# Edge stage: a new order of the per-batch work on the Vector and Tensor engines

A Trainium2 kernel in raw Bass, reviewed for correctness before it was run.

## The reference

~~~python
import numpy as np
import jax
import jax.numpy as jnp
def _softmax(x, axis=-1):
    return jax.nn.softmax(x, axis=axis)
def _gelu(x):
    return jax.nn.gelu(x, approximate=True)
def _silu(x):
    return jax.nn.silu(x)
def _sigmoid(x):
    return jax.nn.sigmoid(x)
def _layernorm(x, axis=-1, eps=1e-05):
    m = jnp.mean(x, axis=axis, keepdims=True)
    v = jnp.var(x, axis=axis, keepdims=True)
    return (x - m) / jnp.sqrt(v + eps)
def _scatter_add(tgt, idx, src, axis=0):
    return tgt.at[idx].add(src)
def _segment_sum(src, seg, n):
    return jax.ops.segment_sum(src, seg, n)
kernel_name = 'mk_gnn_preln_d1_gnn_r8_7d2c9c'
def setup_inputs(seed: int=0):
    np.random.seed(seed)
    _w = jnp.asarray
    def _rec_inputs():
        import jax
        import jax.numpy as jnp
        _gk = jax.random.key(seed)
        x = -0.000202 + 1 * jax.random.normal(jax.random.fold_in(_gk, 1), (6250, 128), jnp.float32)
        src = jax.random.randint(jax.random.fold_in(_gk, 2), (100000,), 0, 6250, jnp.int32)
        dst = jnp.minimum((6250 * jax.random.uniform(jax.random.fold_in(_gk, 3), (100000,)) ** 2.0).astype(jnp.int32), 49999)
        _o = jnp.argsort(dst, stable=True)
        src = src[_o]
        dst = dst[_o]
        edge_type_8 = jax.random.randint(jax.random.fold_in(_gk, 12), (100000,), 0, 8, jnp.int32)
        node_type_8 = jax.random.randint(jax.random.fold_in(_gk, 13), (6250,), 0, 8, jnp.int32)
        return (x, src, dst, edge_type_8, node_type_8)
    x, src, dst, edge_type_8, node_type_8 = _rec_inputs()
    def _L0_gnn_setup():
        import jax, jax.numpy as jnp
        import numpy as np
        N = 6250
        E = 50000
        HID = 128
        H = 8
        HS = HID // H
        TN = 8
        R = 8
        L = 2
        OUT = 128
        EPS = 1e-05
        SQRT_D = float(np.sqrt(HS))
        def typed_linear(x, types, W):
            out = jnp.zeros((x.shape[0], W.shape[-1]), x.dtype)
            for t in range(W.shape[0]):
                out = out + jnp.where((types == t)[:, None], x @ W[t], 0.0)
            return out
        def rel_apply(h, etype, W):
            out = jnp.zeros_like(h)
            for r in range(W.shape[1]):
                out = out + jnp.where((etype == r)[:, None, None], jnp.einsum('ehi,hio->eho', h, W[:, r]), 0.0)
            return out
        def gt_layer(x, src, dst, ntype, etype, Wk, Wq, Wv, Wa, pri, Watt, Wmsg, skip, g, b):
            n = x.shape[0]
            k = typed_linear(x, ntype, Wk).reshape(n, H, HS)
            q = typed_linear(x, ntype, Wq).reshape(n, H, HS)
            v = typed_linear(x, ntype, Wv).reshape(n, H, HS)
            k_j, q_i, v_j = (k[src], q[dst], v[src])
            kw = rel_apply(k_j, etype, Watt)
            a = (kw * q_i).sum(-1) * pri[:, etype].T / SQRT_D
            amax = jax.ops.segment_max(a, dst, num_segments=n)
            ex = jnp.exp(a - amax[dst])
            den = jax.ops.segment_sum(ex, dst, num_segments=n)
            alpha = ex / (den[dst] + 1e-16)
            m = rel_apply(v_j, etype, Wmsg)
            agg = jax.ops.segment_sum(alpha[..., None] * m, dst, num_segments=n)
            out = jax.nn.silu(typed_linear(agg.reshape(n, HID), ntype, Wa))
            al = jax.nn.sigmoid(skip[ntype])[:, None]
            out = out * al + x * (1.0 - al)
            mu = out.mean(-1, keepdims=True)
            var = ((out - mu) ** 2).mean(-1, keepdims=True)
            return (out - mu) / jnp.sqrt(var + EPS) * g + b
        key = jax.random.key(seed)
        ks = jax.random.split(key, 12)
        s = 1.0 / np.sqrt(HID)
        sh = 1.0 / np.sqrt(HS)
        return {'x': jax.random.normal(ks[0], (N, HID), jnp.float32), 'edge_index': jax.random.randint(ks[1], (2, E), 0, N, dtype=jnp.int32), 'ntype': jax.random.randint(ks[2], (N,), 0, TN, dtype=jnp.int32), 'etype': jax.random.randint(ks[3], (E,), 0, R, dtype=jnp.int32), 'Wk': jax.random.normal(ks[4], (L, TN, HID, HID), jnp.float32) * s, 'Wq': jax.random.normal(ks[5], (L, TN, HID, HID), jnp.float32) * s, 'Wv': jax.random.normal(ks[6], (L, TN, HID, HID), jnp.float32) * s, 'Wa': jax.random.normal(ks[7], (L, TN, HID, HID), jnp.float32) * s, 'pri': jnp.ones((L, H, R), jnp.float32), 'Watt': jax.random.normal(ks[8], (L, H, R, HS, HS), jnp.float32) * sh, 'Wmsg': jax.random.normal(ks[9], (L, H, R, HS, HS), jnp.float32) * sh, 'skip': jnp.ones((L, TN), jnp.float32), 'ln_g': jnp.ones((L, HID), jnp.float32), 'ln_b': jnp.zeros((L, HID), jnp.float32), 'Wff': jax.random.normal(ks[10], (HID, OUT), jnp.float32) * s, 'bff': jnp.zeros((OUT,), jnp.float32)}
    _L0_gnn_all = _L0_gnn_setup()
    _L0_gnn_in = {k: v for k, v in _L0_gnn_all.items() if k in ('Wk', 'Wq', 'Wv', 'Wa', 'pri', 'Watt', 'Wmsg', 'skip', 'ln_g', 'ln_b', 'Wff', 'bff')}
    del _L0_gnn_all
    return {'x': x, 'src': src, 'dst': dst, 'edge_type_8': edge_type_8, 'node_type_8': node_type_8, 'L0_gnn_Wk': _L0_gnn_in['Wk'], 'L0_gnn_Wq': _L0_gnn_in['Wq'], 'L0_gnn_Wv': _L0_gnn_in['Wv'], 'L0_gnn_Wa': _L0_gnn_in['Wa'], 'L0_gnn_pri': _L0_gnn_in['pri'], 'L0_gnn_Watt': _L0_gnn_in['Watt'], 'L0_gnn_Wmsg': _L0_gnn_in['Wmsg'], 'L0_gnn_skip': _L0_gnn_in['skip'], 'L0_gnn_ln_g': _L0_gnn_in['ln_g'], 'L0_gnn_ln_b': _L0_gnn_in['ln_b'], 'L0_gnn_Wff': _L0_gnn_in['Wff'], 'L0_gnn_bff': _L0_gnn_in['bff']}
def reference(x, src, dst, edge_type_8, node_type_8, L0_gnn_Wk, L0_gnn_Wq, L0_gnn_Wv, L0_gnn_Wa, L0_gnn_pri, L0_gnn_Watt, L0_gnn_Wmsg, L0_gnn_skip, L0_gnn_ln_g, L0_gnn_ln_b, L0_gnn_Wff, L0_gnn_bff):
    import jax
    import jax.numpy as jnp
    def _L0_gnn_ref(x, edge_index, ntype, etype, Wk, Wq, Wv, Wa, pri, Watt, Wmsg, skip, ln_g, ln_b, Wff, bff):
        import jax, jax.numpy as jnp
        import numpy as np
        N = 6250
        E = 50000
        HID = 128
        H = 8
        HS = HID // H
        TN = 8
        R = 8
        L = 2
        OUT = 128
        EPS = 1e-05
        SQRT_D = float(np.sqrt(HS))
        def typed_linear(x, types, W):
            out = jnp.zeros((x.shape[0], W.shape[-1]), x.dtype)
            for t in range(W.shape[0]):
                out = out + jnp.where((types == t)[:, None], x @ W[t], 0.0)
            return out
        def rel_apply(h, etype, W):
            out = jnp.zeros_like(h)
            for r in range(W.shape[1]):
                out = out + jnp.where((etype == r)[:, None, None], jnp.einsum('ehi,hio->eho', h, W[:, r]), 0.0)
            return out
        def gt_layer(x, src, dst, ntype, etype, Wk, Wq, Wv, Wa, pri, Watt, Wmsg, skip, g, b):
            n = x.shape[0]
            k = typed_linear(x, ntype, Wk).reshape(n, H, HS)
            q = typed_linear(x, ntype, Wq).reshape(n, H, HS)
            v = typed_linear(x, ntype, Wv).reshape(n, H, HS)
            k_j, q_i, v_j = (k[src], q[dst], v[src])
            kw = rel_apply(k_j, etype, Watt)
            a = (kw * q_i).sum(-1) * pri[:, etype].T / SQRT_D
            amax = jax.ops.segment_max(a, dst, num_segments=n)
            ex = jnp.exp(a - amax[dst])
            den = jax.ops.segment_sum(ex, dst, num_segments=n)
            alpha = ex / (den[dst] + 1e-16)
            m = rel_apply(v_j, etype, Wmsg)
            agg = jax.ops.segment_sum(alpha[..., None] * m, dst, num_segments=n)
            out = jax.nn.silu(typed_linear(agg.reshape(n, HID), ntype, Wa))
            al = jax.nn.sigmoid(skip[ntype])[:, None]
            out = out * al + x * (1.0 - al)
            mu = out.mean(-1, keepdims=True)
            var = ((out - mu) ** 2).mean(-1, keepdims=True)
            return (out - mu) / jnp.sqrt(var + EPS) * g + b
        src, dst = (edge_index[0], edge_index[1])
        emb = x
        for l in range(L):
            emb = gt_layer(emb, src, dst, ntype, etype, Wk[l], Wq[l], Wv[l], Wa[l], pri[l], Watt[l], Wmsg[l], skip[l], ln_g[l], ln_b[l])
        return emb @ Wff + bff
    edge_index = jnp.stack([src, dst])
    h = jnp.maximum(_layernorm(x, axis=-1), 0.0)
    x = x + _L0_gnn_ref(h, edge_index, node_type_8, edge_type_8, L0_gnn_Wk, L0_gnn_Wq, L0_gnn_Wv, L0_gnn_Wa, L0_gnn_pri, L0_gnn_Watt, L0_gnn_Wmsg, L0_gnn_skip, L0_gnn_ln_g, L0_gnn_ln_b, L0_gnn_Wff, L0_gnn_bff)
    return x
_drawn_inputs = setup_inputs
def setup_inputs(seed=0):
    import zlib
    import numpy as np
    out = dict(_drawn_inputs(seed))
    spreads = {'L0_gnn_pri': (1.0, 0.2),
     'L0_gnn_skip': (1.0, 0.2),
     'L0_gnn_ln_g': (1.0, 0.2),
     'L0_gnn_ln_b': (0.0, 0.1),
     'L0_gnn_bff': (0.0, 0.1)}
    factors = {}
    for name, (base, spread) in spreads.items():
        noise = np.random.default_rng([zlib.crc32(name.encode()), seed]).standard_normal(out[name].shape)
        drawn = base * np.exp(spread * noise) if base else spread * noise
        out[name] = jnp.asarray(drawn.astype(out[name].dtype))
    for name, factor in factors.items():
        out[name] = (out[name] * factor).astype(out[name].dtype)
    return out
~~~

## The kernel before

This version passed the check below.

Parts that the change does not touch are left out, as marked.

~~~python
import concourse.bass as bass
from concourse import mybir
from contextlib import ExitStack
F32 = mybir.dt.float32
BF16 = mybir.dt.bfloat16
I32 = mybir.dt.int32
ALU = mybir.AluOpType
ACT = mybir.ActivationFunctionType
AX = mybir.AxisListType
P = 128
N = 6250
E = 100000
D = 128
H = 8
HS = D // H
TN = 8
R = 8
L = 2
NT = 50
NP = NT * P
TT = N // P + TN
AWAY = 1e6
G = 14
GH = G * H
B = 56
U = 3
T = B * G
EP = T * P
Q = 112
K7 = T // Q
W = K7 * P
NB = 16
BIG = 1e30
EPS = 1e-5
NOWHERE = 200
# ... lines 36 to 44 left out
def constants(nc, sb, sem, weights):
# ... lines 46 to 63 left out
    with nc.sbuf_tensor("iota_i", [P, P], I32) as iota_i, nc.Block() as block:
# ... lines 65 to 101 left out
def edge_lists(nc, c, sem, x, ntype, dst, src, etype, edge_dst, edge_key, unsorted, tab, scratch, weights):
    full = E // W
    rest = E - full * W
    EVEN = 96
    s = Signals(sem, "lists")
    with ExitStack() as st:
        sb = lambda n, sh, d=F32: st.enter_context(nc.sbuf_tensor(n, sh, d))
        pb = lambda n, sh: st.enter_context(nc.psum_tensor(n, sh, F32))
# ... lines 110 to 270 left out
def edge_sort(nc, c, sem, edge_dst, edge_key, unsorted, slots):
    s = Signals(sem, "sort")
    C1, C2 = 10, 6
    with ExitStack() as st:
        sb = lambda n, sh, d=F32: st.enter_context(nc.sbuf_tensor(f"s_{n}", sh, d))
# ... lines 276 to 281 left out
        ps = st.enter_context(nc.psum_tensor("s_ps", [P, P], F32))
        ps1 = st.enter_context(nc.psum_tensor("s_ps1", [P, 1], F32))
# ... lines 284 to 394 left out
def edge_tables(nc, c, sem, x, edge_dst, edge_key, tab, scratch):
    s = Signals(sem, "tables")
    with ExitStack() as st:
        sb = lambda n, sh, d=F32: st.enter_context(nc.sbuf_tensor(n, sh, d))
# ... lines 399 to 406 left out
        HOTS = 4
        ROUNDS = B // HOTS
        AHEAD = 10
# ... lines 410 to 412 left out
        zero_rank = sb("e_zero_rank", [P, G], BF16)
        has, pre, tot, run, num, cf = (sb(f"e_{n}", [P, NT]) for n in ("has", "pre", "tot", "run", "num", "cf"))
        n_i = sb("e_n_i", [P, NT], I32)
        slot, slot_i = sb("e_slot", [P, NT]), sb("e_slot_i", [P, NT], I32)
# ... lines 417 to 419 left out
        ps_t = [st.enter_context(nc.psum_tensor(f"e_ps_t{u}", [P, K7 + 1, P], F32)) for u in range(2)]
        ps_h = st.enter_context(nc.psum_tensor("e_ps_h", [P, NT], F32))
        ps_s = st.enter_context(nc.psum_tensor("e_ps_s", [P, 256], F32))
        ps_slot = st.enter_context(nc.psum_tensor("e_ps_slot", [P, 512], F32))
        LOADS = 2
        TL = TT // LOADS
        x_in = [s[f"x_in{n}"] for n in range(LOADS)]
        tiles_of = lambda a: a.rearrange("p (q k) -> p k q", k=K7)
        with nc.Block() as block:
            @block.sync
            def _(sp):
# ... lines 431 to 435 left out
                with nc.allow_non_contiguous_dma(reason="a few words, once"):
                    sp.dma_start(w0_d[:, 0:K7], w0_i[0:Q:2, :]).then_inc(s["stored"], 16)
                    sp.dma_start(w0_d[:, K7:G], w0_i[1:Q:2, :]).then_inc(s["stored"], 16)
                    sp.dma_start(w0_d[:, G:NB], w0_i[0:Q:2, 0:NB - G]).then_inc(s["stored"], 16)
                sp.dma_start(scratch["new"].rearrange("(p w) -> p w", w=K7), new_f[:, :]).then_inc(s["stored"], 16)
                sp.dma_start(scratch["pas"].rearrange("(p w) -> p w", w=K7), pas_f[:, :]).then_inc(s["stored"], 16)
                sp.wait_ge(s["rank16"], 1)
# ... lines 443 to 446 left out
                sp.dma_start(tab["w0"][:, :], scratch["w0"].rearrange("(p w) -> p w", p=1)).then_inc(s["rows_in"], 16)
                for to, of in ((tab["new"], scratch["new"]), (tab["pass"], scratch["pas"])):
                    sp.dma_start(to[:, :], of.rearrange("(p w) -> p w", p=1).to_broadcast([H, T])).then_inc(s["rows_in"], 16)
                rank_d = scratch["rank16"][0:EP].rearrange("(b g o e) -> g o b e", g=G, e=P, o=1)
# ... lines 451 to 460 left out
            def _(dve):
# ... lines 462 to 510 left out
                dve.wait_ge(s["counted"], B + 1)
                then(v.tensor_scalar(has[:, :], ps_h[:, :], 1.0, None, ALU.min))
                dve.wait_ge(s["filled"], 2)
                did(v.tensor_copy(num[:, :], n_i[:, :]))
# ... lines 515 to 522 left out
                then(v.tensor_tensor(pre[:, :], pre[:, :], cf[:, :], ALU.subtract))
                then(v.tensor_tensor(pre[:, :], pre[:, :], has[:, :], ALU.mult))
                then(v.tensor_tensor(slot[:, :], cf[:, :], pre[:, :], ALU.add))
                then(v.tensor_copy(slot_i[:, :], slot[:, :]))
# ... lines 527 to 549 left out
            def _(pe):
# ... lines 551 to 573 left out
                pe.wait_ge(s["dv"], 18)
                t.matmul(ps_s[:, 64:64 + NT], c["before"][:, :], has[:, :], start=True, stop=True)
                t.matmul(ps_s[:, 128:128 + NT], c["ones"][:, :], has[:, :], start=True, stop=True).then_inc(s["pe"], 1)
                pe.wait_ge(s["slots"], 2)
                for i in range(NT):
# ... lines 579 to 595 left out
FLAG_STEPS = (10, 20, 30, 40)
def node_stage(nc, c, s, own, spent, l, tab, scratch, acc, weights, out):
    first, last = l == 0, l == L
    KV, NQ, AG = 3, 3, 8
    ABOUT = 4
    GROUPS = -(-NT // ABOUT)
    HALF_R = R * 2 * HS
# ... lines 603 to 607 left out
    with ExitStack() as st:
        sb = lambda n, sh, d=F32: st.enter_context(nc.sbuf_tensor(f"n{l}_{n}", sh, d))
        pb = lambda n, sh: st.enter_context(nc.psum_tensor(f"n{l}_{n}", sh, F32))
# ... lines 611 to 975 left out
                        gather(i + 9 + AG)
                    if real(i):
                        if last:
                            put_out(i)
                        else:
                            put_kv(i)
                    if real(i + 1) and not last:
                        put_q(i + 1)
                over(step)
                for u in range(NQ):
                    pool.wait_ge(q_put[u], count(q_put, u, len(range(u, TT, NQ))))
                if not last:
                    for u in range(KV):
                        pool.wait_ge(kv_put[u], count(kv_put, u, len(range(u, TT, KV))))
FOUR = 4
BANKS = 3
EDGE_TILES = -(-E // P)
SIZES = (G,) * (B - 1) + (EDGE_TILES - (B - 1) * G,)
BATCHES = len(SIZES)
FIRST = tuple(sum(SIZES[:b]) for b in range(BATCHES + 1))
FOURS = tuple(tuple(range(g, min(g + FOUR, n)) for g in range(0, n, FOUR)) for n in SIZES)
GROUP = tuple(sum(len(fours) for fours in FOURS[:b]) for b in range(BATCHES + 1))
UNTIL = tuple(FIRST[b] + four[-1] + 1 for b in range(BATCHES) for four in FOURS[b])
def edge_stage(nc, c, s, rows_in, spent, l, tab, scratch, acc, weights):
    q_in = [s[f"q_in{u}"] for u in range(2)]
    ranks_in = [s[f"ranks_in{u}"] for u in range(2)]
    EARLY = 8
    with ExitStack() as st:
        sb = lambda n, sh, d=F32: st.enter_context(nc.sbuf_tensor(f"g{l}_{n}", sh, d))
        pb = lambda n, sh: st.enter_context(nc.psum_tensor(f"g{l}_{n}", sh, F32))
        rows = [sb(f"rows{j}", [P, G, 2 * D]) for j in range(U)]
        qw = [sb(f"qw{u}", [P, G, D]) for u in range(2)]
        rank_row = sb("rank_row", [P, G * P], BF16)
        hot_t = [sb(f"hot_t{u}", [P, G, P]) for u in range(2)]
        hot = [sb(f"hot{u}", [P, G, P]) for u in range(2)]
        score = sb("score", [P, G, H])
        top, shifted, exp_t, total, alpha = (sb(n, [GH, P]) for n in ("top", "shifted", "exp_t", "total", "alpha"))
        ends = sb("ends", [GH, 4, G])
        tops, sums_of = sb("tops", [H, T + 1]), sb("sums_of", [H, T + 1])
        before, joint, coeff, add = (sb(n, [H, G]) for n in ("before", "joint", "coeff", "add"))
        below, grown, part, share = (sb(n, [H, 2, G]) for n in ("below", "grown", "part", "share"))
        whole = sb("whole", [H, G])
        same = sb("same", [GH, P + 1], BF16)
        scale = [sb(f"scale{u}", [P, 2, G]) for u in range(2)]
        gained = [sb(f"gained{u}", [P, FOUR]) for u in range(BANKS)]
        ps_q = [pb(f"ps_q{u}", [P, FOUR, D]) for u in range(BANKS)]
        ps_sum = [pb(f"ps_sum{u}", [P, FOUR, P]) for u in range(BANKS)]
        ps_a, ps_b = pb("ps_a", [P, 512]), pb("ps_b", [P, 512])
        score_t, ends_ps = ps_a[0:GH, 0:P], ps_a[0:H, P:P + 4 * G]
        fwd, upto, number_ps = ps_a[0:GH, 2 * P:3 * P], ps_a[0:GH, 3 * P:4 * P], ps_a[:, 2 * P - 1:2 * P]
        inverse = fwd
        alpha_ps, scale_ps, row_ps = ps_b[:, 0:GH], ps_b[:, P:P + 2 * G], ps_b[:, 2 * P:3 * P]
        first_top, last_top, first_sum, last_sum = (ends_ps[:, n * G:(n + 1) * G] for n in range(4))
        def over(body, more):
            for b in range(BATCHES + more):
                body(b)
        def in_flight(b):
            return tuple(b - n if 0 <= b - n < BATCHES else None for n in range(3))
        def loaded(b, late):
            return 16 * sum(max(n - EARLY, 0) if late else min(n, EARLY) for n in SIZES[b % U:b + 1:U])
        def windows(engine, regs, b, g):
            if g == 0:
                at, n = FIRST[b] // G * NB, SIZES[b]
                engine.reg_load(regs[0:n], tab["w0"][0:1, at:at + n])
            return engine.snap(regs[g], min_val=0, max_val=N)
        with nc.Block(no_gpsimd_drain=True) as block:
            @block.sync
            def _(sp):
                spent.clear(sp)
                regs = [sp.alloc_register(f"sp_window{l}_{k}") for k in range(G)]
                def ranks(b):
                    of = scratch["rank16"][FIRST[b] * P:FIRST[b + 1] * P].rearrange("(o w) -> o w", o=1)
                    sp.dma_start(rank_row[:, 0:SIZES[b] * P], of.to_broadcast([P, SIZES[b] * P])).then_inc(ranks_in[b % 2], 16)
                def batch(b):
                    if b >= 2:
                        sp.wait_ge(s["spread"], GROUP[b - 1])
                    for g in range(SIZES[b]):
                        w = windows(sp, regs, b, g)
                        sp.dma_start(qw[b % 2][:, g, :], scratch["q"][bass.ds(w, P), :]).then_inc(q_in[b % 2], 16)
                    if b + 1 < BATCHES:
                        sp.wait_ge(s["hot_t"], b + 1)
                        ranks(b + 1)
                ranks(0)
                load_linears(sp, c, weights, l + 1)
                over(batch, 0)
                sp.wait_ge(c["w_in"], 16 * (3 + 4 * min(l + 1, L - 1) + (l + 1) // L))
            @block.gpsimd
            def _(pool):
                g_ = nc.gpsimd
                def batch(b):
                    for g in range(SIZES[b]):
                        if g % FOUR == 0 and b >= U:
                            pool.wait_ge(s["sums"], GROUP[b - U] + g // FOUR + 1)
                        at = FIRST[b] + g
                        g_.indirect_dma_start(out=rows[b % U][:, g, :], out_offset=None, in_=scratch["kv"][:, :],
                                              in_offset=bass.IndirectOffsetOnAxis(ap=tab["key"][:, at:at + 1], axis=0)).then_inc(rows_in[2 * (b % U) + (g >= EARLY)], 16)
                over(batch, 0)
            @block.vector
            def _(dve):
                v = nc.vector
                def one_hot(b):
                    n = SIZES[b]
                    dve.wait_ge(ranks_in[b % 2], 16 * (b // 2 + 1))
                    if b >= 2:
                        dve.wait_ge(s["spread"], GROUP[b - 1])
                    v.tensor_tensor(hot_t[b % 2][:, 0:n, :].rearrange("p g e -> p (g e)"), rank_row[:, 0:n * P], number_ps.to_broadcast([P, n * P]),
                                    ALU.is_equal).then_inc(s["hot_t"], 1)
                def one_hot_by_edge(b):
                    at, n = FIRST[b], SIZES[b]
                    if b >= 1:
                        dve.wait_ge(s["scale_sb"], b)
                    if b >= 2:
                        dve.wait_ge(s["sums"], GROUP[b - 1])
                    v.tensor_tensor(hot[b % 2][:, 0:n, :], tab["rank"][:, at:at + n].rearrange("p (g o) -> p g o", o=1).to_broadcast([P, n, P]),
                                    row_ps.rearrange("p (o r) -> p o r", o=1).to_broadcast([P, n, P]), ALU.is_equal).then_inc(s["hot"], 1)
                def products(b, k):
                    four = FOURS[b][k]
                    if k == 0:
                        dve.wait_ge(rows_in[2 * (b % U)], loaded(b, False))
                    if k * FOUR == EARLY:
                        dve.wait_ge(rows_in[2 * (b % U) + 1], loaded(b, True))
                    half = rows[b % U][:, four[0]:four[-1] + 1, 0:D]
                    dve.wait_ge(s["spread"], GROUP[b] + k + 1)
                    v.tensor_tensor(half, half, ps_q[(GROUP[b] + k) % BANKS][:, 0:len(four), :], ALU.mult).then_inc(s["prod"], 1)
                def scores(b):
                    n = SIZES[b]
                    dve.wait_ge(s["prod"], GROUP[b + 1])
                    v.reduce_sum(score[:, 0:n, :], rows[b % U][:, 0:n, 0:D].rearrange("p g (h d) -> p g h d", h=H),
                                 axis=AX.X).then_inc(s["score"], 1)
                def of_tiles(a, rows_):
                    return c["tile_mask"][0:rows_, :].rearrange("p (o g) -> p o g", o=1).to_broadcast([rows_, 2, G]), \
                        a[0:rows_, 0:P:P - 1].rearrange("p (a o) -> p a o", o=1).to_broadcast([rows_, 2, G])
                def own_maxima(b):
                    m = SIZES[b] * H
                    dve.wait_ge(s["score_t"], b + 1)
                    v.tensor_tensor_scan(fwd[0:m, :], tab["seam"][0:m, b, 0:P], score_t[0:m, :], -BIG, ALU.add, ALU.max).then_inc(s["chain"], 1)
                    dve.wait_ge(s["chain"], b * CHAIN + 1)
                    v.tensor_tensor_scan(top[0:m, ::-1], tab["seam"][0:m, b, 1:P + 1][:, ::-1], fwd[0:m, ::-1], -BIG, ALU.add, ALU.max).then_inc(s["chain"], 1)
                    dve.wait_ge(s["chain"], b * CHAIN + 2)
                    v.tensor_tensor(shifted[0:m, :], score_t[0:m, :], top[0:m, :], ALU.subtract).then_inc(s["shifted"], 1)
                    mask, two = of_tiles(top, m)
                    v.tensor_tensor(ends[0:m, 0:2, :], mask, two, ALU.mult).then_inc(s["ends"], 1)
                def own_shares(b):
                    m = SIZES[b] * H
                    dve.wait_ge(s["exp_t"], b + 1)
                    dve.wait_ge(s["flags"], b + 1)
                    v.tensor_tensor_scan(upto[0:m, :], same[0:m, 0:P], exp_t[0:m, :], 0.0, ALU.mult, ALU.add).then_inc(s["chain"], 1)
                    dve.wait_ge(s["chain"], b * CHAIN + 3)
                    v.tensor_tensor_scan(total[0:m, ::-1], tab["seam"][0:m, b, 1:P + 1][:, ::-1], upto[0:m, ::-1], -BIG, ALU.add, ALU.max).then_inc(s["chain"], 1)
                    dve.wait_ge(s["chain"], b * CHAIN + 4)
                    mask, two = of_tiles(total, m)
                    v.tensor_tensor(ends[0:m, 2:4, :], mask, two, ALU.mult).then_inc(s["ends"], 1)
                    v.reciprocal(inverse[0:m, :], total[0:m, :]).then_inc(s["chain"], 1)
                    dve.wait_ge(s["chain"], b * CHAIN + 5)
                    v.tensor_tensor(alpha[0:m, :], exp_t[0:m, :], inverse[0:m, :], ALU.mult).then_inc(s["alpha"], 1)
                def joined_tops(b):
                    at, n = FIRST[b], SIZES[b]
                    dve.wait_ge(s["ends_ps"], b + 1)
                    v.tensor_tensor_scan(tops[:, at + 1:at + 1 + n], tab["pass"][:, at:at + n], last_top[:, 0:n],
                                         tops[:, at:at + 1], ALU.add, ALU.max).then_inc(s["chain"], 1)
                    dve.wait_ge(s["chain"], b * CHAIN + 6)
                    v.tensor_tensor(before[:, 0:n], tops[:, at:at + n], tab["new"][:, at:at + n], ALU.add).then_inc(s["chain"], 1)
                    dve.wait_ge(s["chain"], b * CHAIN + 7)
                    v.tensor_tensor(joint[:, 0:n], before[:, 0:n], first_top[:, 0:n], ALU.max).then_inc(s["chain"], 1)
                    dve.wait_ge(s["chain"], b * CHAIN + 8)
                    v.tensor_tensor(below[:, 1, 0:n], first_top[:, 0:n], joint[:, 0:n], ALU.subtract).then_inc(s["below"], 1)
                    v.tensor_tensor(below[:, 0, 0:n], before[:, 0:n], joint[:, 0:n], ALU.subtract).then_inc(s["below"], 1)
                def joined_sums(b):
                    at, n = FIRST[b], SIZES[b]
                    dve.wait_ge(s["grown"], b + 1)
                    v.scalar_tensor_tensor(out=coeff[:, 0:n], in0=tab["pass"][:, at:at + n], scalar=0.0, in1=grown[:, 0, 0:n], op0=ALU.is_equal, op1=ALU.mult).then_inc(s["chain"], 1)
                    v.scalar_tensor_tensor(out=add[:, 0:n], in0=tab["pass"][:, at:at + n], scalar=0.0, in1=grown[:, 1, 0:n], op0=ALU.is_lt, op1=ALU.max).then_inc(s["chain"], 1)
                    v.tensor_tensor(part[:, 1, 0:n], grown[:, 1, 0:n], first_sum[:, 0:n], ALU.mult).then_inc(s["chain"], 1)
                    dve.wait_ge(s["chain"], b * CHAIN + 10)
                    v.tensor_tensor(add[:, 0:n], add[:, 0:n], last_sum[:, 0:n], ALU.mult).then_inc(s["chain"], 1)
                    dve.wait_ge(s["chain"], b * CHAIN + 12)
                    v.tensor_tensor_scan(sums_of[:, at + 1:at + 1 + n], coeff[:, 0:n], add[:, 0:n], sums_of[:, at:at + 1],
                                         ALU.mult, ALU.add).then_inc(s["chain"], 1)
                    dve.wait_ge(s["chain"], b * CHAIN + 13)
                    v.tensor_tensor(part[:, 0, 0:n], grown[:, 0, 0:n], sums_of[:, at:at + n], ALU.mult).then_inc(s["chain"], 1)
                    dve.wait_ge(s["chain"], b * CHAIN + 14)
                    v.tensor_tensor(whole[:, 0:n], part[:, 0, 0:n], part[:, 1, 0:n], ALU.add).then_inc(s["chain"], 1)
                    dve.wait_ge(s["chain"], b * CHAIN + 15)
                    v.reciprocal(whole[:, 0:n], whole[:, 0:n]).then_inc(s["chain"], 1)
                    dve.wait_ge(s["chain"], b * CHAIN + 16)
                    v.tensor_tensor(share[:, :, 0:n], part[:, :, 0:n], whole[:, 0:n].rearrange("p (o g) -> p o g", o=1).to_broadcast([H, 2, n]),
                                    ALU.mult).then_inc(s["share"], 1)
                def gains(b, k):
                    four, q = FOURS[b][k], GROUP[b] + k
                    dve.wait_ge(s["scale_sb"], b + 1)
                    dve.wait_ge(s["sums"], q + 1)
                    if q >= BANKS:
                        dve.wait_ge(s["joined"], UNTIL[q - BANKS])
                    v.tensor_tensor(gained[q % BANKS][:, 0:len(four)], ps_sum[q % BANKS][:, 0:len(four), 0], scale[b % 2][:, 1, four[0]:four[-1] + 1],
                                    ALU.mult).then_inc(s["gained"], 1)
                def messages(b):
                    n = SIZES[b]
                    dve.wait_ge(s["alpha_ps"], b + 1)
                    half = rows[b % U][:, 0:n, D:2 * D].rearrange("p g (h d) -> p g h d", h=H)
                    v.tensor_tensor(half, half, alpha_ps[:, 0:n * H].rearrange("p (g h o) -> p g h o", h=H, o=1).to_broadcast([P, n, H, HS]),
                                    ALU.mult).then_inc(s["message"], 1)
                def step(b):
                    new, mid, old = in_flight(b)
                    has = lambda batch, k: batch is not None and k < len(FOURS[batch])
                    if has(new, 0):
                        products(new, 0)
                    if mid is not None:
                        one_hot_by_edge(mid)
                        own_maxima(mid)
                    if has(old, 0):
                        gains(old, 0)
                    if has(new, 1):
                        products(new, 1)
                    if b + 1 < BATCHES:
                        one_hot(b + 1)
                    if mid is not None:
                        own_shares(mid)
                    if has(old, 1):
                        gains(old, 1)
                    if mid is not None:
                        joined_tops(mid)
                        messages(mid)
                        joined_sums(mid)
                    if has(new, 2):
                        products(new, 2)
                    if has(new, 3):
                        products(new, 3)
                    if has(old, 2):
                        gains(old, 2)
                    if new is not None:
                        scores(new)
                    if has(old, 3):
                        gains(old, 3)
                v.memset(acc[:, :], 0.0).then_inc(s["zeroed"], 1)
                v.memset(tops[:, 0:1], -BIG).then_inc(s["zeroed"], 1)
                v.memset(sums_of[:, 0:1], 0.0).then_inc(s["zeroed"], 1)
                v.tensor_copy(number_ps, c["number"][:, :]).then_inc(s["zeroed"], 1)
                v.tensor_copy(row_ps, c["row"][:, :]).then_inc(s["zeroed"], 1)
                dve.wait_ge(s["zeroed"], 5)
                one_hot(0)
                over(step, 2)
            @block.scalar
            def _(act):
                a = nc.scalar
                regs = [act.alloc_register(f"act_window{l}_{k}") for k in range(G)]
                def means(b, k):
                    q = GROUP[b] + k
                    for n, g in enumerate(FOURS[b][k]):
                        w, tile = windows(act, regs, b, g), FIRST[b] + g
                        if n == 0:
                            act.wait_ge(s["gained"], q + 1)
                        if tile == 0:
                            act.wait_ge(s["zeroed"], 5)
                        else:
                            act.wait_ge(s["copied"], tile)
                        a.activation(acc[:, bass.ds(w + 1, P - 1)], ps_sum[q % BANKS][:, n, 1:P], ACT.Copy).then_inc(s["copied"], 1)
                        if tile > 0:
                            act.wait_ge(s["joined"], tile)
                        at = acc[:, bass.ds(w, 1)]
                        a.activation(at, at, ACT.Identity, scale=scale[b % 2][:, 0, g:g + 1], bias=gained[q % BANKS][:, n:n + 1]).then_inc(s["joined"], 1)
                def flags(b):
                    m = SIZES[b] * H
                    if b >= 1:
                        act.wait_ge(s["alpha"], b)
                    a.activation(same[0:m, :], tab["seam"][0:m, b, :], ACT.Relu, bias=c["ones"][0:m, 0:1]).then_inc(s["flags"], 1)
                def step(b):
                    new, mid, old = in_flight(b)
                    has = lambda batch, k: batch is not None and k < len(FOURS[batch])
                    if mid is not None:
                        act.wait_ge(s["shifted"], mid + 1)
                        a.activation(exp_t[0:SIZES[mid] * H, :], shifted[0:SIZES[mid] * H, :], ACT.Exp).then_inc(s["exp_t"], 1)
                    if has(old, 0):
                        means(old, 0)
                    if has(old, 1):
                        means(old, 1)
                    if mid is not None:
                        act.wait_ge(s["below"], 2 * mid + 2)
                        a.activation(grown[:, :, 0:SIZES[mid]], below[:, :, 0:SIZES[mid]], ACT.Exp).then_inc(s["grown"], 1)
                    if has(old, 2):
                        means(old, 2)
                    if mid is not None:
                        act.wait_ge(s["scale_ps"], mid + 1)
                        a.activation(scale[mid % 2][:, :, 0:SIZES[mid]], scale_ps[:, 0:2 * SIZES[mid]].rearrange("p (a g) -> p a g", a=2), ACT.Copy).then_inc(s["scale_sb"], 1)
                    if has(old, 3):
                        means(old, 3)
                    if new is not None:
                        flags(new)
                over(step, 2)
                act.wait_ge(s["joined"], EDGE_TILES)
            @block.tensor
            def _(pe):
                t = nc.tensor
                def sums(b, k):
                    q = GROUP[b] + k
                    if k == 0:
                        pe.wait_ge(s["message"], b + 1)
                        pe.wait_ge(s["hot"], b + 1)
                    if q >= BANKS:
                        pe.wait_ge(s["joined"], UNTIL[q - BANKS])
                    for n, g in enumerate(FOURS[b][k]):
                        ins = t.matmul(ps_sum[q % BANKS][:, n, :], rows[b % U][:, g, D:2 * D], hot[b % 2][:, g, :], start=True, stop=True)
                    ins.then_inc(s["sums"], 1)
                def spread(b, k):
                    q = GROUP[b] + k
                    if k == 0:
                        pe.wait_ge(q_in[b % 2], 16 * sum(SIZES[b % 2:b + 1:2]))
                        pe.wait_ge(s["hot_t"], b + 1)
                    if q >= BANKS:
                        pe.wait_ge(s["prod"], q - BANKS + 1)
                    for n, g in enumerate(FOURS[b][k]):
                        ins = t.matmul(ps_q[q % BANKS][:, n, :], hot_t[b % 2][:, g, :], qw[b % 2][:, g, :], start=True, stop=True)
                    ins.then_inc(s["spread"], 1)
                def step(b):
                    new, mid, old = in_flight(b)
                    has = lambda batch, k: batch is not None and k < len(FOURS[batch])
                    if has(new, 0):
                        spread(new, 0)
                    if mid is not None:
                        m = SIZES[mid] * H
                        pe.wait_ge(s["score"], mid + 1)
                        t.transpose(score_t[0:m, :], score[:, 0:SIZES[mid], :].rearrange("p g h -> p (g h)"), c["ident"][:, :]).then_inc(s["score_t"], 1)
                    if has(new, 1):
                        spread(new, 1)
                    if has(old, 0):
                        sums(old, 0)
                    if has(new, 2):
                        spread(new, 2)
                    if has(old, 1):
                        sums(old, 1)
                    if mid is not None:
                        pe.wait_ge(s["ends"], 2 * mid + 2)
                        pe.wait_ge(s["alpha"], mid + 1)
                        t.matmul(ends_ps, c["head_of_row"][0:m, :], ends[0:m, :, :].rearrange("p a g -> p (a g)"), start=True, stop=True).then_inc(s["ends_ps"], 1)
                        t.transpose(alpha_ps[:, 0:m], alpha[0:m, :], c["ident"][0:m, 0:m]).then_inc(s["alpha_ps"], 1)
                    if has(new, 3):
                        spread(new, 3)
                    if has(old, 2):
                        sums(old, 2)
                    if has(old, 3):
                        sums(old, 3)
                    if mid is not None:
                        pe.wait_ge(s["share"], mid + 1)
                        t.matmul(scale_ps[:, 0:2 * SIZES[mid]], c["head_of_feature"][:, :], share[:, :, 0:SIZES[mid]], start=True, stop=True).then_inc(s["scale_ps"], 1)
                over(step, 2)
CHAIN = 16
def gnn(nc: bass.Bass, x, src, dst, edge_type_8, node_type_8, Wk, Wq, Wv, Wa, pri, Watt, Wmsg, skip, ln_g, ln_b,
        Wff, bff, out):
    weights = dict(Wk=Wk, Wq=Wq, Wv=Wv, Wa=Wa, pri=pri, Watt=Watt, Wmsg=Wmsg, skip=skip, ln_g=ln_g, ln_b=ln_b,
                   Wff=Wff, bff=bff)
    dram = lambda n, sh, d=F32: nc.dram_tensor(n, sh, d, kind="Internal").ap()
    edge_dst, edge_key = dram("edge_dst", [EP + 1], I32), dram("edge_key", [EP], I32)
    scratch = dict(w0=dram("window_starts", [B * NB], I32), agg=dram("node_agg", [NP, D]), rank16=dram("edge_rank16", [EP + G * P], BF16), new=dram("tile_new", [T], BF16),
                   pas=dram("tile_pass", [T], BF16), rows=dram("node_rows", [TT * P, D]),
                   q=dram("node_q", [NP + TT * P, D]), kv=dram("node_kv", [N * R, 2 * D]))
    with ExitStack() as st:
        sb = lambda n, s, d=F32: st.enter_context(nc.sbuf_tensor(n, s, d))
        sem = lambda n: st.enter_context(nc.semaphore(n))
        c = constants(nc, sb, sem, weights)
        tab = dict(key=sb("edge_key_sb", [P, T + U * G], I32), tile_type=sb("tile_type", [1, TT], I32),
                   seam=sb("seam_flags", [GH, B, P + 1], BF16),
                   w0=sb("window_starts_sb", [1, B * NB], I32), new=sb("tile_new_sb", [H, T], BF16),
                   id=sb("node_id", [P, TT], I32), slot=sb("node_slot", [P, TT], I32), sum_row=sb("node_sum_row", [P, TT], I32), type=sb("node_type", [P, TT, TN], BF16))
        tab["pass"] = sb("tile_pass_sb", [H, T], BF16)
        tab["rank"] = sb("edge_rank_sb", [P, T], BF16)
        unsorted = sb("unsorted", [1, 1], I32)
        tab["h"] = sb("node_h", [P, TT, D])
        early = ExitStack()
        tab["x"] = early.enter_context(nc.sbuf_tensor("node_x", [P, TT, D], F32))
        tab["ranks"] = early.enter_context(nc.sbuf_tensor("tile_ranks", [GH, B, P], BF16))
        places = ExitStack()
        tab["row_b"] = places.enter_context(nc.sbuf_tensor("row_b", [P, P], BF16))
        tab["at_place"] = places.enter_context(nc.sbuf_tensor("at_place", [P, NT, P], BF16))
        tab["in_tile"] = places.enter_context(nc.sbuf_tensor("in_tile", [P, NT, TT], BF16))
        edge_lists(nc, c, sem, x, node_type_8, dst, src, edge_type_8, edge_dst, edge_key, unsorted, tab, scratch, weights)
        edge_sort(nc, c, sem, edge_dst, edge_key, unsorted, dram("dst_slots", [NP, 1]))
        edge_tables(nc, c, sem, x, edge_dst, edge_key, tab, scratch)
        places.close()
        own = lambda name, count: [sem(f"{name}{k}") for k in range(count)]
        put = dict(kv_put=own("nodes_kv_put", 3), q_put=own("nodes_q_put", 3), ag_in=own("nodes_ag_in", 8))
        nodes, edges = Signals(sem, "nodes"), Signals(sem, "edges")
        acc = None
        for l in range(L):
            node_stage(nc, c, nodes, put, edges, l, tab, scratch, acc, weights, out)
            if l == 0:
                early.close()
                acc = sb("acc", [P, NP])
            edge_stage(nc, c, edges, own(f"edges{l}_rows_in", 2 * U), nodes, l, tab, scratch, acc, weights)
        node_stage(nc, c, nodes, put, edges, L, tab, scratch, acc, weights, out)
_INS = ["x", "src", "dst", "edge_type_8", "node_type_8"] + ["L0_gnn_" + n for n in (
    "Wk", "Wq", "Wv", "Wa", "pri", "Watt", "Wmsg", "skip", "ln_g", "ln_b", "Wff", "bff")]
def kernel(**inputs):
    import numpy as _np
    import concourse.bacc as _bacc
    from concourse.bass_utils import run_bass_kernel_spmd as _run
    nc = _bacc.Bacc("TRN2", target_bir_lowering=False, num_devices=1)
    arrays, args = {}, []
    for name in _INS:
        a = _np.ascontiguousarray(inputs[name])
        arrays[f"in_{name}"] = a
        args.append(nc.dram_tensor(f"in_{name}", a.shape, mybir.dt.from_np(a.dtype), kind="ExternalInput").ap())
    out = nc.dram_tensor("out_nodes", (N, D), F32, kind="ExternalOutput").ap()
    gnn(nc, *args, out)
    r = _run(nc, [arrays], core_ids=[0])
    return r.results[0]["out_nodes"]
~~~

## The change

The change reorders each step of the edge stage's three-batch pipeline. The Vector engine now builds the next batch's one-hot first, then works through the middle batch's softmax chain. The new batch's products are collected in one run before its scores. The Tensor engine starts with the score transpose and alternates `sums` of the old batch with `spread` of the new one, so that neither engine waits long for the other and the accumulator updates start earlier. No buffer, semaphore or wait value changes.

~~~diff
--- before.py
+++ after.py
@@ -1176,33 +1176,28 @@
                                     ALU.mult).then_inc(s["message"], 1)
                 def step(b):
                     new, mid, old = in_flight(b)
                     has = lambda batch, k: batch is not None and k < len(FOURS[batch])
-                    if has(new, 0):
-                        products(new, 0)
+                    if b + 1 < BATCHES:
+                        one_hot(b + 1)
                     if mid is not None:
-                        one_hot_by_edge(mid)
                         own_maxima(mid)
                     if has(old, 0):
                         gains(old, 0)
-                    if has(new, 1):
-                        products(new, 1)
-                    if b + 1 < BATCHES:
-                        one_hot(b + 1)
                     if mid is not None:
+                        one_hot_by_edge(mid)
                         own_shares(mid)
                     if has(old, 1):
                         gains(old, 1)
                     if mid is not None:
                         joined_tops(mid)
                         messages(mid)
                         joined_sums(mid)
-                    if has(new, 2):
-                        products(new, 2)
-                    if has(new, 3):
-                        products(new, 3)
                     if has(old, 2):
                         gains(old, 2)
+                    for k in range(4):
+                        if has(new, k):
+                            products(new, k)
                     if new is not None:
                         scores(new)
                     if has(old, 3):
                         gains(old, 3)
@@ -1287,36 +1282,36 @@
                     ins.then_inc(s["spread"], 1)
                 def step(b):
                     new, mid, old = in_flight(b)
                     has = lambda batch, k: batch is not None and k < len(FOURS[batch])
-                    if has(new, 0):
-                        spread(new, 0)
                     if mid is not None:
                         m = SIZES[mid] * H
                         pe.wait_ge(s["score"], mid + 1)
                         t.transpose(score_t[0:m, :], score[:, 0:SIZES[mid], :].rearrange("p g h -> p (g h)"), c["ident"][:, :]).then_inc(s["score_t"], 1)
+                    if has(old, 0):
+                        sums(old, 0)
+                    if has(new, 0):
+                        spread(new, 0)
+                    if has(old, 1):
+                        sums(old, 1)
                     if has(new, 1):
                         spread(new, 1)
-                    if has(old, 0):
-                        sums(old, 0)
-                    if has(new, 2):
-                        spread(new, 2)
-                    if has(old, 1):
-                        sums(old, 1)
                     if mid is not None:
                         pe.wait_ge(s["ends"], 2 * mid + 2)
                         pe.wait_ge(s["alpha"], mid + 1)
                         t.matmul(ends_ps, c["head_of_row"][0:m, :], ends[0:m, :, :].rearrange("p a g -> p (a g)"), start=True, stop=True).then_inc(s["ends_ps"], 1)
                         t.transpose(alpha_ps[:, 0:m], alpha[0:m, :], c["ident"][0:m, 0:m]).then_inc(s["alpha_ps"], 1)
-                    if has(new, 3):
-                        spread(new, 3)
                     if has(old, 2):
                         sums(old, 2)
+                    if has(new, 2):
+                        spread(new, 2)
                     if has(old, 3):
                         sums(old, 3)
                     if mid is not None:
                         pe.wait_ge(s["share"], mid + 1)
                         t.matmul(scale_ps[:, 0:2 * SIZES[mid]], c["head_of_feature"][:, :], share[:, :, 0:SIZES[mid]], start=True, stop=True).then_inc(s["scale_ps"], 1)
+                    if has(new, 3):
+                        spread(new, 3)
                 over(step, 2)
 CHAIN = 16
 def gnn(nc: bass.Bass, x, src, dst, edge_type_8, node_type_8, Wk, Wq, Wv, Wa, pri, Watt, Wmsg, skip, ln_g, ln_b,
         Wff, bff, out):
~~~

## The check

The check is the build for the chip, then a run in the instruction-level simulator with its race detector on. The run must end, and the outputs must be finite and agree with the reference within bounds. The ways it can end:

A. it passes
B. a data race: two accesses to the same memory (SBUF, PSUM or DRAM) that nothing orders, a PSUM bank conflict among them
C. a semaphore race: a wait that different increments can meet, or an increment or clear that is not ordered with a wait and can change what the wait sees
D. deadlock or hang: instructions wait on each other for ever, whether the build finds the cycle, the simulator stops, or the run times out
E. NaN or inf turns up in an output or on the way
F. wrong values: finite, but they differ from the reference by more than the check allows
G. a read of memory that was never written or still holds another tile's data, or an access out of bounds
H. the build refuses the kernel: no space, an operand or instruction that the hardware rules do not allow, or a check of the builder such as low-precision accumulation
I. the chip stops the program with an error

## The review, before the run

Sizes: `EDGE_TILES` = 782, so 55 batches have 14 tiles (groups of 4, 4, 4, 2) and the last has 12 (three groups). `GROUP[b]` = 4b up to b = 55, and `GROUP[56]` = 223. At step b, new = b, mid = b-1 and old = b-2.

**Deadlock, `ps_q` ring.** `spread(b,k)` waits for `prod` at 4b+k-2. For k = 0, 1, 2 that is 4b-2, 4b-1 and 4b, all produced in step b-1. For k = 3 it is 4b+1, which is `products(b,0)`. That follows `gains(old,2)`, which needs `sums(old,2)`, and the Tensor engine issues `sums(old,2)` before `spread(b,3)`. No cycle.

**Deadlock, `ps_sum` ring.** `sums(old,0..2)` need `joined` from means of batch b-3, which the Scalar engine finished in step b-1. `sums(old,3)` needs `means(old,0)`, which needs only `gains(old,0)`. Safe.

**Deadlock, softmax chain.** The order is `score_t`, `own_maxima`, `exp_t`, `own_shares`, `ends_ps` and `alpha_ps`, `joined_tops`, `grown`, `joined_sums`, `share`, `scale_ps`. `grown` sits behind `means(old,1)`, whose `gains(old,1)` precedes `joined_tops`. No cycle. The short last batch and steps 56 and 57 also drain.

**SBUF buffers.**
- `hot_t`: `one_hot(b+1)` waits for `spread` at `GROUP[b]`, which covers batch b-1. Safe.
- `rank_row`: refilled only after `hot_t` reaches b+1. Safe.
- `hot`: the wait for `sums` at `GROUP[mid-1]` covers batch mid-2. Safe.
- `rows`: the gathers wait per group on `sums` of batch b-3. Safe.
- `score`: rewritten only after `own_maxima(mid)` has seen `score_t`. Safe.
- `scale`, `gained`, `same`, `exp_t` and `ends`: same guards as before. Safe.

**Semaphore counts.** `chain` still gets 16 increments per batch in the same order. `prod`, `spread`, `sums` and `gained` still rise in group order.

**PSUM bank `ps_b`.** It holds `alpha_ps`, `scale_ps` and `row_ps`. `one_hot_by_edge(mid)` reads `row_ps` after `dve.wait_ge(s["scale_sb"], b)`. It still precedes `alpha(mid)`, for which the transpose into `alpha_ps` waits. `messages` precedes `share`, and `share` gates `scale_ps`. Every pair is ordered.

**PSUM bank `ps_a`: the place that deserves the least trust.** It holds `score_t` (columns 0 to 127), `ends_ps`, `fwd`, `upto` and `number_ps = ps_a[:, 2 * P - 1:2 * P]`. Every `one_hot` reads `number_ps.to_broadcast([P, n * P])`, so it occupies this bank on all 128 partitions for up to 1792 elements.

Before the change, `one_hot(b+1)` came after `own_maxima(mid)`, which waits for `score_t`, and before `own_shares(mid)`, whose `alpha` gates `ends_ps`. The read therefore sat between two Tensor writes of the bank.

Now `one_hot(b+1)` opens the Vector step. Its waits are `ranks_in` and `spread` at `GROUP[b]`, and both concern work before the transpose. On the Tensor side, step b now opens with `pe.wait_ge(s["score"], mid + 1)` and the transpose into `score_t[0:m, :]`. That count comes from `scores(b-1)`, which the Vector engine issues just before `one_hot(b+1)`, with at most one short `gains` between.

Nothing makes the transpose wait for `hot_t` at b+2, and nothing makes `one_hot(b+1)` wait for `score_t` at b.

Step 1 shows it. `scores(0)` raises `score` to 1 and releases the transpose of batch 0. The Vector engine goes straight to `one_hot(2)`. Its ranks were requested once `hot_t` reached 2, early in step 0, and `spread` is already 4. The Vector engine then reads `ps_a` column 255 for about 1.9 µs while the Tensor engine writes columns 0 to 127 on partitions 0 to 111.

The bytes differ, but bank and quadrants are the same. The Trainium skill's page "PSUM — Partial Sum Buffer" says such accesses collide whatever the column and must be guarded by bank and quadrant. The pair recurs up to step 54, in both layers. Simulated values would be unaffected, so the race detector is what should stop the run.

**Numerics.** The arithmetic and its operands are unchanged. Only a detector that compares byte addresses alone would let this pass.

Chances: A 12%, B 80%, C 1%, D 3%, E 0.5%, F 1%, G 1%, H 0.5%, I 1%.

Forecast: B.

## The result

The version failed with a data race.

~~~text
PsumBankConflict: PSUM bank conflict (core 0): DVE READ(g0_ps_a) and the earlier PE WRITE(g0_ps_a) both use PSUM bank 6, partitions 0-31, and nothing orders them: the earlier instruction is PE instruction #1608 and engine DVE is only synchronized with PE instructions through #1607. Two engines may not access one 2048-byte PSUM bank within the same 32-partition quadrant at the same time, reads included and whether or not their bytes overlap (here partitions 0-111 on PE and 0-127 on DVE): the bank is one single-ported RAM per partition and the hardware does not arbitrate. On trn2 the NEFF runs to completion and NRT reports TRAINIUM_NC_ERROR_TYPE_PSUM_COLLISION (NRT_EXEC_COMPLETED_WITH_ERR, code 1004), a colliding read can return corrupted data and a colliding Activation or DVE write is mostly dropped; measured for every pairing of a PE write, an Activation read or write and a DVE read or write in one block, clean across quadrants and across banks. Order the two with a semaphore wait, or put them on different banks. (neuron-cc's scheduler fences such pairs, in a pass concourse does not run; Tile serializes the accesses to each PSUM bank.)
Prior Instruction I-30859 :  PE Matmult wait:S[edges_score]>=1 out=[dt.float32@g0_ps_a_set:[[512, 112], [1, 128]]] in=[dt.float32@ident_set:[[128, 128], [1, 128]], dt.float32@g0_score_set:[[112, 128], [1, 112]]] start_tensor_calc=True stop_tensor_calc=True is_transpose=True tile_size=(128, 128) tile_position=(0, 0)  update:S[edges_score_t]++1
Current Instruction I-13263 : DVE TensorTensor wait:S[edges_spread]>=4 out=[dt.float32@g0_hot_t0_set:[[1792, 128], [1, 1792]]] in=[dt.bfloat16@g0_rank_row_set:[[1792, 128], [1, 1792]], dt.float32@g0_ps_a_set+255:[[512, 128], [0, 1792]]] op=AluOpType.is_equal  update:S[edges_hot_t]++1
~~~

## The repair

A later version passed the same check. Against the failing version:

~~~diff
--- before.py
+++ after.py
@@ -1171,35 +1171,38 @@
                 def messages(b):
                     n = SIZES[b]
                     dve.wait_ge(s["alpha_ps"], b + 1)
                     half = rows[b % U][:, 0:n, D:2 * D].rearrange("p g (h d) -> p g h d", h=H)
                     v.tensor_tensor(half, half, alpha_ps[:, 0:n * H].rearrange("p (g h o) -> p g h o", h=H, o=1).to_broadcast([P, n, H, HS]),
                                     ALU.mult).then_inc(s["message"], 1)
                 def step(b):
                     new, mid, old = in_flight(b)
                     has = lambda batch, k: batch is not None and k < len(FOURS[batch])
+                    if mid is not None:
+                        if mid < BATCHES - 1:
+                            one_hot_by_edge(mid)
+                        own_maxima(mid)
+                    if has(old, 0):
+                        gains(old, 0)
                     if b + 1 < BATCHES:
                         one_hot(b + 1)
                     if mid is not None:
-                        own_maxima(mid)
-                    if has(old, 0):
-                        gains(old, 0)
-                    if mid is not None:
-                        one_hot_by_edge(mid)
                         own_shares(mid)
                     if has(old, 1):
                         gains(old, 1)
                     if mid is not None:
                         joined_tops(mid)
                         messages(mid)
                         joined_sums(mid)
                     if has(old, 2):
                         gains(old, 2)
+                    if new == BATCHES - 1:
+                        one_hot_by_edge(new)
                     for k in range(4):
                         if has(new, k):
                             products(new, k)
                     if new is not None:
                         scores(new)
                     if has(old, 3):
                         gains(old, 3)
                 v.memset(acc[:, :], 0.0).then_inc(s["zeroed"], 1)
                 v.memset(tops[:, 0:1], -BIG).then_inc(s["zeroed"], 1)
~~~

## Which parts matter

Each of these was run through the same check:

- only the part of the repair at lines 1180 to 1180 (from `if b + 1 < BATCHES:`) of the failing version: failed with a data race ("RaceCondition: Single-core race (core 0) / READ(g0_ps_a) without proper synchronization with prior op WRITE(g0_ps_a) which is DVE instruction #575, but this READ is only synchronized with DVE instructions through #571. / Prior Instruction I-13273 : DVE TensorScalarPtr wait:S[edges_score_t]>=1 out=[dt.float32@g0_ps_a_set+256:[[512, 112], [1, 128]]] in=[dt.bfloat16@seam_flags_set:[[7224, 112], [1, 128]], -1000000000000000000000000000000, dt.float32@g0_ps_a_set:[[512, 112], [1, 128]]] op0=AluOpType.add reverse0=False op1=AluOpType.max reverse1=False apply_t")
- only the part of the repair at lines 1183 to 1187 (from `own_maxima(mid)`) of the failing version: failed with a data race, as before
- only the part of the repair at lines 1197 to 1197 (from `for k in range(4):`) of the failing version: failed with a data race, as before
- the repair without its part at lines 1180 to 1180 (from `if b + 1 < BATCHES:`) of the failing version: failed with a data race, as before
- the repair without its part at lines 1183 to 1187 (from `own_maxima(mid)`) of the failing version: failed with a data race ("RaceCondition: Single-core race (core 0) / READ(g0_ps_a) without proper synchronization with prior op WRITE(g0_ps_a) which is DVE instruction #575, but this READ is only synchronized with DVE instructions through #571. / Prior Instruction I-13273 : DVE TensorScalarPtr wait:S[edges_score_t]>=1 out=[dt.float32@g0_ps_a_set+256:[[512, 112], [1, 128]]] in=[dt.bfloat16@seam_flags_set:[[7224, 112], [1, 128]], -1000000000000000000000000000000, dt.float32@g0_ps_a_set:[[512, 112], [1, 128]]] op0=AluOpType.add reverse0=False op1=AluOpType.max reverse1=False apply_t")
- the repair without its part at lines 1197 to 1197 (from `for k in range(4):`) of the failing version: deadlocked ("DeadlockException: Deadlock detected! / simulate(): machine quiescent with 5 timeline(s) still parked — deadlock: /   core 0 I-17586: parked on SemWait { wait: SyncWait { sync_type: semaphore, id: 185, ant_name: Some("edges_sums"), wait_mode: sem_ge_imm, wait_value: Some(221), wait_reg: None }, receive_overhead_ns: 11 }")

## Why

**The fault.** `number_ps` is `ps_a[:, 2 * P - 1:2 * P]`, so every `one_hot` reads the PSUM tensor `ps_a` on all 128 partitions. The score transpose writes `score_t`, which is `ps_a[0:GH, 0:P]`, in the same bank. The change puts

`if b + 1 < BATCHES:`
`one_hot(b + 1)`

first in the Vector step, ahead of `own_maxima(mid)`. Only `own_maxima` carries `dve.wait_ge(s["score_t"], b + 1)`, the wait that places the Vector engine after the transpose.

**How the message comes about.** The printed read waits for `edges_spread` at 4 and writes `g0_hot_t0`. `one_hot(b)` waits for `GROUP[b - 1]` and writes `hot_t[b % 2]`. `GROUP[1]` is 4, so this is `one_hot(2)`, issued in step 1. The printed transpose waits for `edges_score` at 1, which is `mid` = 0, also step 1.

`scores(0)` is the last Vector work of step 0, and it releases the transpose. The Vector engine then goes straight to `one_hot(2)`. Its waits, on ranks and on spread, concern earlier work.

The Tensor engine's step 0 ends with `spread(0, 3)`, which raises `spread` to 4, and its step 1 opens with the transpose. That fits the report: the Vector engine is synchronized through PE #1607, and the transpose is #1608. In the other direction, the transpose waits for `score` only, never for `hot_t`. The columns differ (255 against 0 to 127), but the bank and quadrants are shared.

**What removes it.** The part at line 1180 adds `one_hot_by_edge(mid)`, `own_maxima(mid)` and `gains(old, 0)` before `one_hot(b + 1)`. The part at lines 1183 to 1187 deletes the old copies. Together they are one move, and `one_hot(b + 1)` again follows the wait on `score_t`. The next Tensor write to the bank, `ends_ps`, waits for `alpha`, which `own_shares` raises after `one_hot`. Both sides are ordered by real waits, so this is a cure and does not merely silence the check.

**The runs of parts.**
- Every variant without the part at 1180 still fails with a data race, as before, because `one_hot` still opens the step.
- With 1180 but without 1183 to 1187, `own_maxima` stands twice. The printed writer is its first scan, writing `fwd` at column 256. The first copy has already raised `chain`, so the waits in the second copy are met too early and `fwd` is read unordered. This race comes from the half-applied edit. The second copy stands after `one_hot(b + 1)` in the code, so the run got past that read without the bank report.
- Without the part at 1197, `if mid < BATCHES - 1:` skips the last batch, so `hot` stops at 55. In code order, the Tensor engine's `sums(55, 0)` waits for `hot` at 56, which no instruction supplies. On the Vector engine, `gains(55, 0)` waits for `sums` at 221 (`GROUP[55]` is 220), the wait in the message. This is a missing increment, not a cycle.

**What has nothing to do with the fault.** The special case for the last batch, `if new == BATCHES - 1:`, only makes up for the guard that the repair itself adds. The Tensor engine's new order stays in the passing version.

**Not settled.** Moving only the two `one_hot(b + 1)` lines to between `own_maxima(mid)` and `own_shares(mid)` should be enough, with `one_hot_by_edge(mid)` left where it was; not run. The part at 1180 moves both, so no run separates them. The new Vector order with the old Tensor order was not run either. There too nothing would order the pair, since `spread(new, 0)` does not need `one_hot(b + 1)`.

## On a chip

Yes, whenever the two overlap in time: the Trainium skill's page "PSUM — Partial Sum Buffer" says a Tensor write and a Vector read on one bank and quadrant are not arbitrated, that the run ends with status 1004 even at disjoint columns, and that colliding reads mostly return wrong data. The page describes the wrong elements as values from a later column of the reader's own stream; this stream repeats column 255, so whether `number_ps` would come out wrong is not settled. By the code, a wrong `number_ps` would spoil `hot_t` and with it the scores. How often they would overlap on silicon rests on timing that no run shows.

## The review in hindsight

The review named the right letter, pair and trip. The deciding step was to treat `ps_a` as one bank and list everything it holds, including `number_ps`, a constant that is read but never rewritten in the loop. It then asked what each order of the code implied: "Before the change, `one_hot(b+1)` came after `own_maxima(mid)`, which waits for `score_t`". From there it checked both directions: "Nothing makes the transpose wait for `hot_t` at b+2, and nothing makes `one_hot(b+1)` wait for `score_t` at b."

Its step 1 trace matches the report: `score` at 1, `spread` at 4, column 255 against columns 0 to 127. Its finding that the Tensor engine's new order has no deadlock is supported by the passing version, which keeps that order beside a slightly different Vector order. No real flaw shows.

## What to carry to other kernels

When work is reordered within one engine, list the waits that each moved instruction used to inherit from the instructions before it; a move can lose an ordering although no wait is edited. Do this per PSUM bank and quadrant rather than per byte, and count every read of a constant parked in a bank as an access to it. When an edit moves a call, make sure it is neither left twice nor dropped on one trip: the runs of parts show an early-satisfied wait from the first and a hang from the second.
